# A change to a kernel

A Trainium2 kernel in raw Bass. Each change is traced through the code before it is run; then its result is given, and at the end why.

## The inputs

From the reference program:

~~~python
kernel_name = 'mk_adaln_attn_ffn_d1_seqx_r8_9083c5'
~~~

The reference program's inputs, by name, type and shape:

~~~text
x: float32 [64, 32, 128]
cond_1024: float32 [64, 128]
mask_Bx1x1xS_ff0: float32 [64, 1, 1, 32]
L0_cond_c_attn_w: float32 [128, 384]
L0_cond_c_attn_b: float32 [384]
L0_cond_c_proj_w: float32 [128, 128]
L0_cond_c_proj_b: float32 [128]
L0_cond_uk_w: float32 [128, 128]
L0_cond_uk_b: float32 [128]
L0_cond_uv_w: float32 [128, 128]
L0_cond_uv_b: float32 [128]
L0_attn_q_proj_w: float32 [128, 128]
L0_attn_k_proj_w: float32 [128, 128]
L0_attn_v_proj_w: float32 [128, 128]
L0_attn_b_proj_w: float32 [4, 128]
L0_attn_q_conv_w: float32 [128, 4]
L0_attn_k_conv_w: float32 [128, 4]
L0_attn_v_conv_w: float32 [128, 4]
L0_attn_fir_short_w: float32 [4, 32, 7]
L0_attn_fir_long_w: float32 [4, 32, 31]
L0_attn_alpha: float32 [4, 1]
L0_attn_gmix_w1: float32 [256, 128]
L0_attn_gmix_b1: float32 [256]
L0_attn_gmix_w2: float32 [16, 256]
L0_attn_gmix_b2: float32 [16]
L0_attn_o_norm_w: float32 [32]
L0_attn_o_proj_w: float32 [128, 128]
L0_cond2_WQ_w: float32 [128, 1024]
L0_cond2_WQ_b: float32 [1024]
L0_cond2_WK_w: float32 [128, 1024]
L0_cond2_WK_b: float32 [1024]
L0_cond2_WV_w: float32 [128, 1024]
L0_cond2_WV_b: float32 [1024]
L0_cond2_WO_w: float32 [1024, 128]
L0_cond2_WO_b: float32 [128]
L0_ffn_router_w: float32 [8, 128]
L0_ffn_router_b: float32 [8]
L0_ffn_fc1_w: float32 [8, 512, 128]
L0_ffn_fc1_b: float32 [8, 512]
L0_ffn_fc2_w: float32 [8, 128, 512]
L0_ffn_fc2_b: float32 [8, 128]
L0_ffn_layer_scale: float32 [8, 128]
~~~

## The kernel

This version passes the check below. Parts that the changes do not touch are left out, as marked.

~~~python
import numpy as np
import concourse.bass as bass
from concourse import mybir
from contextlib import ExitStack
NB, L, D = 64, 32, 128
N = NB * L
P = 128
T = N // P
J = P // L
CH = 4
NC = N // CH
H1, D1 = 16, 8
G1 = 4
K1 = L + 1
H2, D2 = 4, 32
# ... lines 16 to 22 left out
TH, NH = T // 2, N // 2
# ... lines 24 to 47 left out
def program(nc, xT, w, cst, mask, fc1, fc2, xscr, yscr, nscr, vscr, uscr, zscr, out):
    fp32, i32 = mybir.dt.float32, mybir.dt.int32
    ALU, ACT, AX = mybir.AluOpType, mybir.ActivationFunctionType, mybir.AxisListType
# ... lines 51 to 53 left out
    with ctx:
        def sb(name, cols, parts=P, dt=fp32):
            return ctx.enter_context(nc.sbuf_tensor(name, [parts, cols], dt))
        def sem(name):
            return ctx.enter_context(nc.semaphore(name))
        W = sb("W", WW)
        Cn = sb("Cn", CW)
        XT = sb("XT", N)
        hT = sb("hT", N)
        Z2 = sb("Z2", T * P, 64)
        kimg = sb("kimg", NB)
# ... lines 65 to 67 left out
        SM = sb("SM", 2464)
        AR = sb("AR", AREA)
        PS = ctx.enter_context(nc.psum_tensor("PS", [P, 8, 512], fp32))
        def wt(name, a=0, b=None):
            o, n = wo[name]
            return W[:, o + a:o + (n if b is None else b)]
        def cs(name, a=0, b=None):
            o, n = co[name]
            return Cn[:, o + a:o + (n if b is None else b)]
# ... lines 77 to 84 left out
        def br(at, n):
            return AR[:, AREA_A + at:AREA_A + at + n]
        def bank(i, cols=512, at=0):
            return PS[:, i, at:at + cols]
        Qd = ar(0, 4096).rearrange("p (g n) -> p g n", g=G1)
        K0 = ar(4096, 1056).rearrange("p (g t k) -> p g t k", g=G1, t=TH)
# ... lines 91 to 108 left out
        pre = [br(1120 * i, 1120).rearrange("p (b l) -> p b l", b=NB // 2) for i in range(3)]
        qkv = [br(3360 + NH * i, NH) for i in range(3)]
        qkv3 = [x.rearrange("p (b l) -> p b l", b=NB // 2) for x in qkv]
        sqr = [br(0, NH), br(NH, NH)]
        g1T = br(0, 2 * NH).rearrange("p (m n) -> p m n", m=2)
        fl = br(2240, NH).rearrange("p (b l) -> p b l", b=NB // 2)
        O = br(3360, NH).rearrange("p (t h c) -> p t h c", t=TH, h=H2)
        OS = br(4384, NH).rearrange("p (t h c) -> p t h c", t=TH, h=H2)
        OT = br(5408, NH)
        VB = br(6432, NH).rearrange("p (h t c) -> p h t c", h=H2, t=TH)
# ... lines 119 to 125 stand in the diff
        UT = br(12576, NH).rearrange("p (h t c) -> p h t c", h=H2, t=TH)
        GA = br(13600, 2048).rearrange("p (h t n) -> p h t n", h=H2, t=TH)
        BR = br(15648, 4096).rearrange("p (t r h c) -> p t r h c", t=TH, r=4, h=H2)
        beta, nk, nq, cf1, cf2 = (small(TH * H2).rearrange("p (h t) -> p h t", h=H2) for _ in range(5))
        gate, mu, sd, bmx = (small(TH * 16).rearrange("p (t r h) -> p t r h", t=TH, r=4) for _ in range(4))
# ... lines 131 to 170 left out
        s_x = [sem(f"x{c}_in") for c in range(CH)]
        s_img, s_imgsb = sem("img_ps"), sem("img_sb")
        s_qp, s_kp, s_qsw, s_ksw = sem("q_ps"), sem("k_ps"), sem("q_swz"), sem("k_swz")
        s_zero, s_k00 = sem("zeroed"), sem("k_img_slot")
        s_vie, s_z1p, s_z1 = sem("vie"), sem("z1_ps"), sem("z1_sb")
        s_ak, s_ak3, s_z2p, s_z2s, s_z2d, s_z2 = sem("ak_ps"), sem("ak_sb"), sem("z2_ps"), sem("z2_sb"), sem("z2_dram"), sem("z2_in")
        s_mk = sem("mask_sum")
        a_kx, a_s, a_s1, a_mx, a_s3, a_p, a_pn, a_xr = (sem(f"a_{n}") for n in ("kx", "s", "s1", "mx", "s3", "p", "pn", "xr"))
        a_pie, a_t, a_pt, a_v, a_vt, a_vx, a_pv, a_at, a_h, a_hs = (
            sem(f"a_{n}") for n in ("pie", "t", "pt", "v", "vt", "vx", "pv", "at", "h", "hs"))
# ... lines 181 to 189 stand in the diff
             "q qs k ks kx t ts s s1 mx s3 p pn ptc pie ptd pit pits pv at y ys yt ytm lg zero").split())
# ... lines 191 to 194 left out
        d_ga = [sem(f"d_ga{c}") for c in range(CH)]
        block = ctx.enter_context(nc.Block())
        USES = []
        for half in range(2):
# ... lines 199 to 202 left out
        def use(half, name, n=0):
            i = USES.index((half, name, n))
            return 6 + i % 2, b_full[i % 2], b_free[i % 2], i // 2 + 1
        def await_full(eng, *u):
            b, full, _, n = use(*u)
            eng.wait_ge(full, n)
            return b
        def await_freed(eng, *u):
            _, _, free, n = use(*u)
            eng.wait_ge(free, n)
        def freed(ins, *u):
            ins.then_inc(use(*u)[2], 1)
# ... lines 215 to 275 left out
        def _(pool):
            mv = mask.rearrange("(t j) k -> j t k", j=J)
            pool.memset(Mk[:, :, :], 0.0).then_inc(s_mk, 1)
            pool.memset(Qd, 0.0).then_inc(s_zero, 1)
            pool.wait_ge(s_mk, 1)
            for j in range(J):
                pool.dma_start(Mk[32 * j:32 * j + 32, :, 1:K1], mv[j:j + 1].broadcast_to([32, T, L])).then_inc(s_am, 16)
            pool.wait_ge(s_c, 16)
            pool.wait_ge(s_imgsb, 2)
            pool.tensor_tensor(vie, vimg[:, :].rearrange("p (b o) -> p b o", o=1).broadcast_to([P, NB, H1]),
                               cs("hm16").rearrange("p (o h) -> p o h", o=1).broadcast_to([P, NB, H1]), ALU.mult).then_inc(s_vie, 1)
            pool.wait_ge(s_am, 16 * J)
# ... lines 288 to 296 stand in the diff
                                   hm4, ALU.mult).then_inc(a_kx, 1)
            def repeat(t):
                pool.wait_ge(s_x[t // 4], 16)
                if t >= 1:
                    pool.wait_ge(a_v, t)
                pool.tensor_copy(Xr, XT[:, t * P:(t + 1) * P].rearrange("p (j o n) -> p j o n", j=J, o=1).broadcast_to([P, J, 4, L])).then_inc(a_xr, 1)
            def shift(t):
                pool.wait_ge(a_mx, t + 1)
                pool.tensor_tensor(S2[:, t % 2], S2[:, t % 2], mx1[:, t % 2].rearrange("p (h o) -> p h o", o=1).broadcast_to([P, H1, K1]),
                                   ALU.subtract).then_inc(a_s3, 1)
# ... lines 307 to 312 left out
            def tile1(t):
                if t < T:
                    expand(t)
                    repeat(t)
                if 1 <= t <= T:
                    values(t - 1)
                    shift(t - 1)
            def q_sum(half):
                for i in range(1, 4):
# ... lines 322 to 324 left out
                    pool.tensor_tensor(qkv3[0], qkv3[0], prod[i % 2], ALU.add).then_inc(b_qa, 1)
            def v_scaled(half):
                pool.wait_ge(b_coef, half + 1)
                for c in range(2):
                    await_freed(pool, half, f"vt{c}")
                if half:
                    pool.wait_ge(b_solved, 1)
                pool.tensor_tensor(VB, BR[:, :, 2].rearrange("p t h c -> p h t c"),
                                   cf1.rearrange("p h (t o) -> p h t o", o=1).broadcast_to([P, H2, TH, D2]), ALU.mult).then_inc(b_vb, 1)
            def couplings(half):
# ... lines 335 to 353 stand in the diff
                    v = BR[:, 4 * g:4 * g + 4, 0:1]
                    pool.tensor_tensor(v.rearrange("p t r h c -> p t (r h) c"), v.rearrange("p t r h c -> p t (r h) c"),
                                       gate[:, 4 * g:4 * g + 4, 0:1].rearrange("p t r (h o) -> p t (r h) o", o=1).broadcast_to([P, 4, H2, D2]), ALU.mult).then_inc(b_mixp, 1)
            def zero3():
                pool.wait_ge(a_h, T)
                pool.wait_ge(a_s, T)
                pool.memset(kx3, 0.0).then_inc(c_zero, 1)
                pool.memset(Zt, 0.0).then_inc(d_zt, 1)
            def shift3(t):
                pool.wait_ge(c_mx, t + 1)
                pool.tensor_tensor(Sc, Sc, mx3.rearrange("p (h o) -> p h o", o=1).broadcast_to([P, H3, K3]), ALU.subtract).then_inc(c_s3, 1)
            def diag3(t):
# ... lines 366 to 368 left out
                pool.tensor_tensor(PTd, PTc.rearrange("p (h o q) -> p h o q", h=H3, o=1).broadcast_to([P, H3, 2, L]),
                                   cs("jm2").rearrange("p (o i u) -> p o i u", o=1, u=1).broadcast_to([P, H3, 2, L]), ALU.mult).then_inc(c_ptd, 1)
            def tile3(t):
                if t >= 1:
                    diag3(t - 1)
                if t < T:
# ... lines 375 to 381 stand in the diff
                    piece(0)
# ... lines 383 to 404 left out
                                            in_offset=bass.IndirectOffsetOnAxis(ap=gI[:, s * T + t:s * T + t + 1], axis=0)).then_inc(d_ga[t // 4], 16)
# ... lines 406 to 431 stand in the diff
                    pe.wait_ge(s_z1, t // 4 - 1)
                ins = mm(PS[0:64, 6 + (t // 4) % 2, (t % 4) * P:(t % 4 + 1) * P], vie[:, J * t:J * t + J, :], wt("cproj"), start=True, stop=True)
# ... lines 434 to 442 left out
            def image_output(r):
                pe.wait_ge(s_ak3, 2)
                if r:
                    pe.wait_ge(s_z2s, 1)
                for i in range(8):
                    h = 8 * r + i
                    o = 64 * (h % 2)
                    ins = mm(PS[0:64, 6 + (h % 2), (i // 2) * P:(i // 2 + 1) * P], av3[o:o + 64, (h // 2) * NB:(h // 2 + 1) * NB],
                             wt("wo3", (h // 2) * P, (h // 2 + 1) * P)[o:o + 64], start=True, stop=True)
# ... lines 452 to 459 stand in the diff
                             Kx[:, t % 2, g].rearrange("p h k -> p (h k)"), start=True, stop=True)
                ins.then_inc(a_s, 1)
            def v_rows(t):
                pe.wait_ge(a_xr, t + 1)
# ... lines 464 to 470 stand in the diff
                ins.then_inc(a_v, 1)
            def turn(t):
# ... lines 473 to 479 left out
                pe.transpose(PS[0:64, 4, 0:P], Pie1[:, t % 2].rearrange("p j h -> p (j h)"), ident).then_inc(a_t, 1)
# ... lines 481 to 490 left out
            def project(t):
                pe.wait_ge(a_at, t + 1)
                mm(PS[:, 4, P:2 * P], Z1[:, t, :], PiT1[0:64, t % 2], start=True, stop=False)
# ... lines 494 to 502 stand in the diff
                    weigh(t - 2)
                    project(t - 2)
                if 1 <= t <= T:
                    turn(t - 1)
# ... lines 507 to 511 left out
            def filled(ins, half, name, n=0):
# ... lines 513 to 519 stand in the diff
                        pe.wait_ge(a_hs, 4 * n + 4)
                        b = take(half, name, c)
                        filled(mm(bank(b), wt(name + "pT"), hT[:, n * NC:(n + 1) * NC], start=True, stop=True), half, name, c)
            def v_turn(half):
# ... lines 524 to 535 left out
            def norms(half):
# ... lines 537 to 542 left out
            def gram(half, name, lhs, rhs):
                for h in range(H2):
                    b = take(half, name, h)
                    for t in range(TH):
                        for f in range(2):
                            c0 = t * P + 64 * f
# ... lines 549 to 557 stand in the diff
                    m, c = n // 2, n % 2
                    b = take(half, "g1", n)
                    filled(mm(bank(b), wt("gw1T", m * P, (m + 1) * P), hT[:, (2 * half + c) * NC:(2 * half + c + 1) * NC], start=True, stop=True), half, "g1", n)
                for n in (2, 3):
                    await_freed(pe, half, "g1", n)
# ... lines 563 to 567 left out
            def filters_turn(half):
# ... lines 569 to 576 left out
            def read_out(half):
# ... lines 578 to 586 left out
            def out_proj(half):
                for c in range(2):
                    pe.wait_ge(b_on, 2 * half + c + 1)
# ... lines 590 to 593 left out
                for c in range(2):
                    await_freed(pe, half, "ot", c)
                    b = take(half, "op", c)
                    filled(mm(bank(b), wt("opT"), OT[:, c * NC:(c + 1) * NC], start=True, stop=True), half, "op", c)
# ... lines 598 to 605 stand in the diff
                    pe.wait_ge(c_ys, t)
                pe.transpose(PS[0:64, 4, 0:P], Pie3.rearrange("p j h -> p (j h)"), ident).then_inc(c_pit, 1)
# ... lines 608 to 640 left out
            def turn3(t):
                pe.wait_ge(c_ys, t + 1)
                pe.transpose(bank(5, P), YT, ident)
                mm(bank(5, E, P), YT, wt("rwT"), start=True, stop=True).then_inc(c_yt, 1)
            def tile3(t):
                if t < T:
                    if t % (T // CH) == 0:
                        await_freed(pe, t // TH, "op", t // 4 % 2)
# ... lines 649 to 660 stand in the diff
                    scores3(t)
                if t >= 1:
                    output3(t - 1)
                    turn3(t - 1)
            image_values()
            for t in range(TH):
                tile1(t)
# ... lines 668 to 684 stand in the diff
                tile3(t)
# ... lines 686 to 688 left out
            mm(bank(2, 2 * T * E), cs("ones"), ohf, start=True, stop=True).then_inc(d_cum, 1)
# ... lines 690 to 723 left out
        def _(act):
            A = act.activation
            act.wait_ge(s_w, 16)
# ... lines 727 to 741 stand in the diff
                if t >= 2:
                    act.wait_ge(a_pie, t - 1)
                A(P1[:, t % 2].rearrange("p h k -> p (h k)"), S2[:, t % 2].rearrange("p h k -> p (h k)"), ACT.Exp).then_inc(a_p, 1)
            def turned(t):
# ... lines 746 to 748 left out
                A(PT1[:, t % 2].rearrange("p g n -> p (g n)"), bank(2), ACT.Copy).then_inc(a_pt, 1)
                if t >= 2:
                    act.wait_ge(a_h, t - 1)
                A(PiT1[0:64, t % 2], PS[0:64, 4, 0:P], ACT.Copy).then_inc(a_pt, 1)
            def weighed(t):
                act.wait_ge(a_pv, t + 1)
                A(aT1[:, t % 2], bank(5, P), ACT.Copy).then_inc(a_at, 1)
            def projected(t):
# ... lines 757 to 764 stand in the diff
                    weighed(t - 2)
# ... lines 766 to 771 stand in the diff
                act.wait_ge(b_pad, half + 1)
                for i, name in ((2, "v"), (1, "k"), (0, "q")):
                    for c in range(2):
                        b = await_full(act, half, name, c)
                        out_of_bank(pre[i][:, 16 * c:16 * c + 16, 3:PADW], bank(b).rearrange("p (b l) -> p b l", l=L), half, name, c)
            def v_rows_out(half):
                act.wait_ge(b_cv, 2 * half + 1)
                A(qkv[2], qkv[2], ACT.Silu).then_inc(b_silu, 1)
                act.wait_ge(b_cv, 2 * half + 2)
# ... lines 781 to 787 left out
                for c in range(2):
                    b = await_full(act, half, f"vt{c}")
# ... lines 790 to 792 left out
                b = await_full(act, half, "beta")
                freed(A(beta, bank(b, TH * H2).rearrange("p (t h) -> p h t", h=H2), ACT.Sigmoid), half, "beta")
            def squares(half):
                act.wait_ge(b_silu, 3 * half + 3)
                A(sqr[1], qkv[1], ACT.Square).then_inc(b_sq, 1)
                A(sqr[0], qkv[0], ACT.Square).then_inc(b_sq, 1)
# ... lines 799 to 806 stand in the diff
                        A(prod[lag % 2][:, :, 0:L - lag], qkv3[2][:, :, 0:L - lag], ACT.Copy, scale=wt("firs", 6 - lag, 7 - lag)).then_inc(b_fm, 1)
                    else:
                        A(fs, qkv3[2], ACT.Copy, scale=wt("firs", 6, 7)).then_inc(b_fm, 1)
            def gelus(half):
                for n in range(4):
# ... lines 812 to 827 stand in the diff
                A(gate, gate, ACT.Exp).then_inc(b_exp, 1)
            def finish(half):
                act.wait_ge(b_mix, half + 1)
                A(OS, O, ACT.Square).then_inc(b_osq, 1)
                act.wait_ge(b_ors, 2 * half + 1)
                A(oms, oms, ACT.Sqrt).then_inc(b_ors, 1)
                for c in range(2):
# ... lines 835 to 842 stand in the diff
            def softexp3(t):
# ... lines 844 to 847 left out
            def image3s(t):
                act.wait_ge(c_pit, t + 1)
                A(PiT3, PS[0:64, 4, 0:P], ACT.Copy).then_inc(c_pits, 1)
# ... lines 851 to 863 left out
            def tile3(t):
                if t < T:
                    if t == 0:
                        act.wait_ge(c_zero, 1)
                    project3s(t, qs, "bq3", c_q, c_qs)
                if t >= 1:
                    image3s(t - 1)
                if t < T:
                    if t >= 1:
                        act.wait_ge(c_kx, t)
                    project3s(t, kpl, "bk3", c_k, c_ks)
                if t >= 1:
                    weighed3(t - 1)
                if t < T:
                    keys3s(t)
                if t >= 1:
# ... lines 880 to 886 stand in the diff
            act.wait_ge(s_wb, 16)
# ... lines 888 to 893 left out
            for t in range(TH):
                tile1(t)
                if t in (1, 3):
                    r = t // 2
                    act.wait_ge(s_z2p, r + 1)
                    for o in range(2):
# ... lines 900 to 917 stand in the diff
                tile3(t)
# ... lines 919 to 925 left out
        def _(dve):
            chain = [0]
            def link(ins):
# ... lines 929 to 948 stand in the diff
                    dve.scalar_tensor_tensor(out=S2[:, t % 2, 8 * i:8 * i + 8, :], in0=PS[:, i, 0:264].rearrange("p (h k) -> p h k", h=8),
                                             scalar=float(1.0 / np.sqrt(np.float32(D1))),
                                             in1=cs("c01").rearrange("p (o k) -> p o k", o=1).broadcast_to([P, 8, K1]),
                                             op0=ALU.mult, op1=ALU.mult).then_inc(a_s1, 1)
                dve.wait_ge(a_s1, 2 * t + 2)
                link(dve.tensor_tensor(S2[:, t % 2], S2[:, t % 2], Mk[:, t:t + 1, :].broadcast_to([P, H1, K1]), ALU.add))
                dve.tensor_reduce(mx1[:, t % 2], S2[:, t % 2], AX.X, ALU.max).then_inc(a_mx, 1)
# ... lines 956 to 961 left out
            def norm1(t):
# ... lines 963 to 967 left out
                dve.tensor_tensor(Pn1.rearrange("p (h k) -> p h k", h=H1), P1[:, t % 2, :, 1:K1],
                                  rs1.rearrange("p (h o) -> p h o", o=1).broadcast_to([P, H1, L]), ALU.mult).then_inc(a_pn, 1)
# ... lines 970 to 994 stand in the diff
                for name in ("beta", "nk", "nq"):
                    await_freed(dve, half, name)
                dve.reciprocal(nq, nq)
# ... lines 998 to 1009 stand in the diff
                    dve.wait_ge(b_silu, 3 * half + 1)
                    link(dve.tensor_scalar(fl, v, wt("firl", 30, 31), None, ALU.mult))
                for lag in range(max(a, 1), b):
                    ins = dve.scalar_tensor_tensor(out=fl[:, :, lag:L], in0=v[:, :, 0:L - lag], scalar=wt("firl", 30 - lag, 31 - lag),
                                                   in1=fl[:, :, lag:L], op0=ALU.mult, op1=ALU.add)
                    if lag < 30:
                        link(ins)
# ... lines 1017 to 1025 stand in the diff
                    dve.wait_ge(b_pn, 16 * J * (half + 1))
                for j in range(a, b):
                    m = L - 1 - j
                    link(dve.tensor_tensor(tmpU[:, 0:m, :], PN[:, j + 1:L, j:j + 1].broadcast_to([P, m, D2]),
                                           U[:, j:j + 1, :].broadcast_to([P, m, D2]), ALU.mult))
                    ins = dve.tensor_tensor(U[:, j + 1:L, :], U[:, j + 1:L, :], tmpU[:, 0:m, :], ALU.add)
                    if j < L - 2:
                        link(ins)
                    else:
                        ins.then_inc(b_solved, 1)
            def stats(half):
                for name in ("fs", "fl"):
                    for c in range(2):
                        await_freed(dve, half, name, c)
                for g in range(2):
                    t = slice(4 * g, 4 * g + 4)
# ... lines 1042 to 1047 stand in the diff
                    b = await_full(dve, half, "o", n)
                    o = slice(64 * f, 64 * f + 64)
                    freed(dve.tensor_tensor(BR[o, 4 * c:4 * c + 4, 3], PS[o, b, :].rearrange("p (t h c) -> p t h c", t=4, h=H2),
                                            nq[o, :, 4 * c:4 * c + 4].rearrange("p h (t u) -> p t h u", u=1).broadcast_to([64, 4, H2, D2]), ALU.mult), half, "o", n)
                for n in range(2, 4):
# ... lines 1053 to 1066 stand in the diff
                link(dve.tensor_scalar(bmx, bmx, 1.0 / 3.0, None, ALU.mult))
                al = wt("alphar").rearrange("p (o u h) -> p o u h", o=1, u=1).broadcast_to([P, TH, 4, H2])
# ... lines 1069 to 1072 left out
                dve.tensor_tensor(gate, gate, bc(lmx), ALU.subtract).then_inc(b_ee, 1)
            def mixed(half):
                bc = lambda x: x.rearrange("p t (o h) -> p t o h", o=1).broadcast_to([P, TH, 4, H2])
                dve.wait_ge(b_exp, half + 1)
# ... lines 1077 to 1123 left out
            def norm3(t):
# ... lines 1125 to 1132 left out
                dve.tensor_tensor(Pie3, sm3.rearrange("p (o h) -> p o h", o=1).broadcast_to([P, J, H3]),
                                  cs("jm4").rearrange("p (j o) -> p j o", o=1).broadcast_to([P, J, H3]), ALU.mult).then_inc(c_pie, 1)
                dve.wait_ge(c_pn, t + 1)
                if t >= 1:
                    dve.wait_ge(c_ptd, t)
                dve.transpose(PTc, Pn3).then_inc(c_ptc, 1)
# ... lines 1139 to 1155 stand in the diff
                tile1(t)
            dve.wait_ge(s_wb, 16)
            dve.wait_ge(s_z2d, 16)
# ... lines 1159 to 1176 stand in the diff
                tile3(t)
            dve.wait_ge(c_lg, T)
# ... lines 1179 to 1181 left out
            dve.tensor_tensor(LG, LG, eb(lm), ALU.subtract).then_inc(d_ex, 1)
# ... lines 1183 to 1207 left out
            st = lambda x: x.rearrange("p (s t) -> p s t", s=2)
# ... lines 1209 to 1277 left out
def kernel(**inputs):
# ... lines 1279 to 1284 left out
    A, G, S, F = "L0_cond_", "L0_attn_", "L0_cond2_", "L0_ffn_"
# ... lines 1286 to 1318 left out
~~~

## The check

Each version is built for the chip and then run in the instruction-level simulator with its race detector on. The run must end, and the outputs must be finite and agree with the reference within bounds. A version can fail by a data race, a semaphore race, a deadlock, NaN or inf, wrong values, a read of memory that it has not written, or a refusal by the build. The simulator fills memory that was never written with NaN and refuses most reads of bytes that still belong to an earlier tile. The race detector takes semaphore waits and drains, with what follows from them, as order. Queue order serves between TensorE's matmuls and transposes, except in the row-tile case below; on another engine it does not order a compute instruction's write after an earlier compute instruction's read, whatever the distance. It also counts as data races, when nothing orders them, two engines on one PSUM bank and 32-partition quadrant, reads included; two matmuls from different row tiles of one tiling mode into one bank and quadrant; and two Pool instructions in which different Q7 cores both read or both write the same 16 partitions, the cores being counted from each operand's start partition. A wait on an engine's compute instruction covers its earlier compute instructions. Most reads of SBUF or PSUM bytes last written under another tensor's name are refused, padding included.

## Change 1, to the kernel above

~~~diff
--- before.py
+++ after.py
@@ -119,7 +119,8 @@
         PN = br(6432, NH).rearrange("p (i k) -> p i k", i=L)
         U = br(7456, NH).rearrange("p (i c) -> p i c", i=L)
         prod = [br(8480 + NH * i, NH).rearrange("p (b l) -> p b l", b=NB // 2) for i in range(2)]
-        DV = br(8480, 2 * NH).rearrange("p (s n) -> p s n", s=4)
+        DV = br(8480, 3 * NH).rearrange("p (t r c) -> p t r c", t=TH, r=3)
+        DD = br(2240, NH).rearrange("p (t h c) -> p t h c", t=TH, h=H2)
         fs = br(10528, NH).rearrange("p (b l) -> p b l", b=NB // 2)
         GN = br(11552, 2048).rearrange("p (h t n) -> p h t n", h=H2, t=TH)
         tmpU = br(11552, 31 * L).rearrange("p (i c) -> p i c", i=31)
@@ -181,9 +182,9 @@
         ch_v, ch_a = sem("dve_chain"), sem("act_chain")
         b_full, b_free = [sem(f"b_full{i}") for i in range(2)], [sem(f"b_free{i}") for i in range(2)]
         (b_pad, b_cv, b_silu, b_qm, b_qa, b_sq, b_coef, b_vb, b_gsc, b_vd, b_u0, b_nd, b_pn, b_solved, b_ud,
-         b_fm, b_fa, b_fl, b_st, b_dev, b_dsq, b_std, b_stds, b_ee, b_exp, b_wts, b_mixp, b_mix, b_osq, b_ors, b_on,
+         b_fm, b_fa, b_fl, b_st, b_dev, b_dd, b_ddsq, b_dsq, b_std, b_stds, b_ee, b_exp, b_wts, b_mixp, b_mix, b_osq, b_ors, b_on,
          b_utm) = (sem(f"b_{n}") for n in (
-             "pad cv silu qm qa sq coef vb gsc vd u0 nd pn solved ud fm fa fl st dev dsq std stds ee exp wts "
+             "pad cv silu qm qa sq coef vb gsc vd u0 nd pn solved ud fm fa fl st dev dd ddsq dsq std stds ee exp wts "
              "mixp mix osq ors on utm").split())
         (c_q, c_qs, c_k, c_ks, c_kx, c_t, c_ts, c_s, c_s1, c_mx, c_s3, c_p, c_pn, c_ptc, c_pie, c_ptd, c_pit, c_pits, c_pv, c_at,
          c_y, c_ys, c_yt, c_ytm, c_lg, c_zero) = (sem(f"c_{n}") for n in (
@@ -288,9 +289,9 @@
             pool.tensor_tensor(Mk[:, :, :], Mk[:, :, :], cs("nonc").rearrange("p (o k) -> p o k", o=1).broadcast_to([P, T, K1]), ALU.add).then_inc(s_mk, 1)
             hm4 = cs("hm4").rearrange("p (o h u) -> p o h u", o=1, u=1).broadcast_to([P, G1, 4, K1])
             def expand(t):
-                if t % TH == 0:
-                    pool.wait_ge(s_k00, 16 * (t // TH + 1))
-                    pool.wait_ge(s_ksw, 16 * (t // TH + 1))
+                if t % 4 == 0:
+                    pool.wait_ge(s_k00, 16 * (t // 4 + 1))
+                    pool.wait_ge(s_ksw, 16 * (t // 4 + 1))
                 if t >= 2:
                     pool.wait_ge(a_s, t - 1)
                 pool.tensor_tensor(Kx[:, t % 2], K0[:, :, t % TH, :].rearrange("p g (o k) -> p g o k", o=1).broadcast_to([P, G1, 4, K1]),
@@ -335,19 +336,17 @@
                 for h in range(H2):
                     await_freed(pool, half, "gn", h)
                     pool.tensor_tensor(GN[:, h], GN[:, h], cf2[:, h].rearrange("p (t o) -> p t o", o=1).broadcast_to([P, TH, 64]), ALU.mult).then_inc(b_gsc, 1)
-            def short_sum(half):
-                for lag in range(1, 7):
+            def short_sum(half, a, b):
+                for lag in range(a, b):
                     pool.wait_ge(b_fm, 7 * half + lag + 1)
                     if lag > 1:
                         pool.wait_ge(b_fa, 6 * half + lag - 1)
                     pool.tensor_tensor(fs[:, :, lag:L], fs[:, :, lag:L], prod[lag % 2][:, :, 0:L - lag], ALU.add).then_inc(b_fa, 1)
             def deviations(half):
-                for i in range(TH):
-                    pool.wait_ge(b_st, 2 * half + i // 4 + 1)
-                    if i >= 4:
-                        pool.wait_ge(b_std, TH * half + i - 3)
-                    pool.tensor_tensor(DV[:, i % 4].rearrange("p (r c) -> p r c", c=D2), BR[:, i].rearrange("p r h c -> p (r h) c"),
-                                       mu[:, i].rearrange("p r (h o) -> p (r h) o", o=1).broadcast_to([P, 16, D2]), ALU.subtract).then_inc(b_dev, 1)
+                pool.wait_ge(b_st, half + 1)
+                for t in range(TH):
+                    pool.tensor_tensor(DV[:, t].rearrange("p r (h c) -> p (r h) c", h=H2), BR[:, t, 0:3].rearrange("p r h c -> p (r h) c"),
+                                       mu[:, t, 0:3].rearrange("p r (h o) -> p (r h) o", o=1).broadcast_to([P, 12, D2]), ALU.subtract).then_inc(b_dev, 1)
             def mix(half):
                 pool.wait_ge(b_wts, half + 1)
                 for g in range(2):
@@ -375,7 +374,8 @@
                     shift3(t)
             for t in range(TH + 1):
                 tile1(t)
-            PIECES = ((), (q_sum,), (), (v_scaled, couplings), (short_sum,), (), (), (deviations,))
+            PIECES = ((), (q_sum,), (lambda h: short_sum(h, 1, 3),), (v_scaled, couplings, lambda h: short_sum(h, 3, 5)),
+                      (lambda h: short_sum(h, 5, 7),), (), (deviations,), ())
             for i, pieces in enumerate(PIECES):
                 tile1(TH + 1 + i)
                 for piece in pieces:
@@ -406,26 +406,17 @@
         @block.tensor
         def _(pe):
             mm = pe.matmul
-            def q_proj(half):
-                if half:
-                    pe.wait_ge(a_s1, T)
-                for c in range(2):
-                    n = 2 * half + c
-                    pe.wait_ge(s_x[n], 16)
-                    ins = mm(bank(c), wt("wqkv", 0, D), XT[:, n * NC:(n + 1) * NC], start=True, stop=True)
-                ins.then_inc(s_qp, 1)
-            def k_proj(half):
-                if half:
-                    pe.wait_ge(s_qsw, 32)
-                for c in range(2):
-                    n = 2 * half + c
-                    ins = mm(bank(c if half else 2 + c), wt("wqkv", D, 2 * D), XT[:, n * NC:(n + 1) * NC], start=True, stop=True)
-                ins.then_inc(s_kp, 1)
+            def q_proj(n):
+                pe.wait_ge(s_x[n], 16)
+                mm(bank(n if n < 2 else 6), wt("wqkv", 0, D), XT[:, n * NC:(n + 1) * NC], start=True, stop=True).then_inc(s_qp, 1)
+            def k_proj(n):
+                mm(bank(2 + n if n < 2 else 7), wt("wqkv", D, 2 * D), XT[:, n * NC:(n + 1) * NC], start=True, stop=True).then_inc(s_kp, 1)
             pe.wait_ge(s_w, 16)
             mm(bank(4, NB), wt("ukT"), wt("condT"), start=True, stop=True)
             mm(bank(4, NB, NB), wt("uvT"), wt("condT"), start=True, stop=True).then_inc(s_img, 1)
-            q_proj(0)
-            k_proj(0)
+            for n in range(2):
+                q_proj(n)
+                k_proj(n)
             pe.wait_ge(s_vie, 1)
             for t in range(T):
                 if t % 4 == 0 and t >= 8:
@@ -452,8 +443,10 @@
                 ins.then_inc(s_z2p, 1)
             def scores(t):
                 pe.wait_ge(a_kx, t + 1)
-                pe.wait_ge(s_qsw, 16 * (t // TH + 1))
-                if t % TH:
+                pe.wait_ge(s_qsw, 16 * (t // 4 + 1))
+                if t == 0:
+                    pe.wait_ge(s_qsw, 32)
+                else:
                     pe.wait_ge(a_s1, 2 * t)
                 for g in range(G1):
                     ins = mm(PS[:, g // 2, (g % 2) * 132:(g % 2 + 1) * 132], Qd[:, g, (t % TH) * P:(t % TH + 1) * P],
@@ -464,7 +457,7 @@
                 if t >= 1:
                     pe.wait_ge(a_vt, t)
                 if t == 0:
-                    pe.wait_ge(s_ksw, 16)
+                    pe.wait_ge(s_ksw, 32)
                 for j in range(J):
                     ins = mm(PS[:, 3, j * P:(j + 1) * P], Xr[:, j].rearrange("p o n -> p (o n)"),
                              wt("wqkv", 2 * D, 3 * D), start=True, stop=True)
@@ -494,9 +487,15 @@
                 mm(PS[:, 4, P:2 * P], wt("cproj"), aT1[:, t % 2], start=False, stop=True).then_inc(a_h, 1)
             def tile1(t):
                 if t < T:
-                    if t == TH:
-                        q_proj(1)
-                        k_proj(1)
+                    if t in (5, 8):
+                        n = 2 if t == 5 else 3
+                        if n == 2:
+                            pe.wait_ge(s_z2s, 2)
+                        else:
+                            pe.wait_ge(s_qsw, 48)
+                            pe.wait_ge(s_ksw, 48)
+                        q_proj(n)
+                        k_proj(n)
                     scores(t)
                     v_rows(t)
                 if t >= 2:
@@ -513,7 +512,8 @@
                 ins.then_inc(use(half, name, n)[1], 1)
             def proj(half):
                 if half == 0:
-                    pe.wait_ge(s_z2s, 2)
+                    pe.wait_ge(s_qsw, 64)
+                    pe.wait_ge(s_ksw, 64)
                 for i, name in ((2, "v"), (1, "k"), (0, "q")):
                     for c in range(2):
                         n = 2 * half + c
@@ -549,9 +549,10 @@
                             ins = mm(PS[64 * f:64 * f + 64, b, 64 * t:64 * t + 64], lhs[32 * h:32 * h + 32, c0:c0 + 64],
                                      rhs[32 * h:32 * h + 32, c0:c0 + 64], start=True, stop=True)
                     filled(ins, half, name, h)
-            def grams(half):
+            def couplings(half):
                 pe.wait_ge(b_silu, 3 * half + 3)
                 gram(half, "gn", qkv[1], qkv[1])
+            def readings(half):
                 gram(half, "ga", qkv[1], qkv[0])
             def gates(half):
                 for n in range(4):
@@ -598,8 +599,11 @@
             def proj3(t, name, done):
                 x = XT[:, t * P:(t + 1) * P]
                 for c in range(C3):
+                    if name == "wk3" and c % 4 == 0:
+                        pe.wait_ge(c_qs, 2 * t + 1 + c // 4)
                     ins = mm(PS[:, c // 4, (c % 4) * P:(c % 4 + 1) * P], wt(name, c * P, (c + 1) * P), x, start=True, stop=True)
-                ins.then_inc(done, 1)
+                    if c % 4 == 3:
+                        ins.then_inc(done, 1)
             def image3(t):
                 pe.wait_ge(c_pie, t + 1)
                 if t >= 1:
@@ -649,12 +653,9 @@
                     if t >= 1:
                         pe.wait_ge(c_ts, 2 * t)
                     proj3(t, "wq3", c_q)
+                    proj3(t, "wk3", c_k)
                 if t >= 1:
                     image3(t - 1)
-                if t < T:
-                    pe.wait_ge(c_qs, 2 * t + 2)
-                    proj3(t, "wk3", c_k)
-                if t >= 1:
                     weigh3(t - 1)
                 if t < T:
                     keys3(t)
@@ -668,17 +669,17 @@
                 if t in (1, 3):
                     image_output(t // 2)
             tile1(TH)
-            PIECES = (proj, v_turn, norms, grams, gates, filters_turn, None, read_out)
-            for i, piece in enumerate(PIECES):
+            PIECES = ((proj,), (v_turn,), (norms,), (couplings,), (readings,), (gates, filters_turn), (), (read_out,))
+            for i, pieces in enumerate(PIECES):
                 tile1(TH + 1 + i)
-                if piece:
+                for piece in pieces:
                     piece(0)
             tile1(T + 1)
             out_proj(0)
             pe.wait_ge(s_z2, 16)
-            for i, piece in enumerate(PIECES):
+            for i, pieces in enumerate(PIECES):
                 tile3(i)
-                if piece:
+                for piece in pieces:
                     piece(1)
             out_proj(1)
             for t in range(TH, T + 1):
@@ -727,15 +728,15 @@
             act.wait_ge(s_img, 1)
             A(kimg[:, :], bank(4, NB), ACT.Identity, bias=wt("ukb")).then_inc(s_imgsb, 1)
             A(vimg[:, :], bank(4, NB, NB), ACT.Identity, bias=wt("uvb")).then_inc(s_imgsb, 1)
-            def k_swizzle(half):
-                act.wait_ge(s_kp, half + 1)
-                b = 0 if half else 2
-                kps = PS[:, b:b + 2, :].rearrange("p c (t j n) -> p c t j n", j=J, n=L)
-                if half:
-                    act.wait_ge(a_kx, TH)
+            def k_swizzle(n):
+                act.wait_ge(s_kp, n + 1)
+                kps = bank(2 + n if n < 2 else 7).rearrange("p (t j n) -> p t j n", j=J, n=L)
+                if n >= 2:
+                    act.wait_ge(a_kx, 4 * (n - 1))
+                s = 4 * (n % 2)
                 for g in range(G1):
                     for j in range(J):
-                        A(K0[32 * j:32 * j + 32, g, :, 1:K1].rearrange("p (c t) n -> p c t n", c=2), kps[32 * g:32 * g + 32, :, :, j, :], ACT.Identity,
+                        A(K0[32 * j:32 * j + 32, g, s:s + 4, 1:K1], kps[32 * g:32 * g + 32, :, j, :], ACT.Identity,
                           bias=wt("bk1")[32 * g:32 * g + 32]).then_inc(s_ksw, 1)
             def softexp(t):
                 act.wait_ge(a_s3, t + 1)
@@ -757,8 +758,6 @@
                 act.wait_ge(a_h, t + 1)
                 A(hT[:, t * P:(t + 1) * P], bank(4, P, P), ACT.Identity, bias=wt("cpb")).then_inc(a_hs, 1)
             def tile1(t):
-                if t == TH:
-                    k_swizzle(1)
                 if 1 <= t <= T:
                     softexp(t - 1)
                 if t >= 2:
@@ -766,6 +765,8 @@
                     projected(t - 2)
                 if 1 <= t <= T:
                     turned(t - 1)
+                if t in (5, 8):
+                    k_swizzle(2 if t == 5 else 3)
             def out_of_bank(dst, src, *u, func=ACT.Copy, **kw):
                 freed(A(dst, src, func, **kw), *u)
             def inputs(half):
@@ -799,8 +800,8 @@
                 for name, x in (("nk", nk), ("nq", nq)):
                     b = await_full(act, half, name)
                     freed(A(x, bank(b, TH * H2).rearrange("p (t h) -> p h t", h=H2), ACT.Sqrt), half, name)
-            def short_taps(half):
-                for lag in range(7):
+            def short_taps(half, a, b):
+                for lag in range(a, b):
                     if lag >= 3:
                         act.wait_ge(b_fa, 6 * half + lag - 2)
                     if lag:
@@ -812,16 +813,22 @@
                     m, c = n // 2, n % 2
                     b = await_full(act, half, "g1", n)
                     freed(A(g1T[:, m, c * NC:(c + 1) * NC], bank(b), ACT.Gelu, bias=wt("gb1", m, m + 1)), half, "g1", n)
+                b = await_full(act, half, "g2")
+                freed(A(gate.rearrange("p t r h -> p (t r h)"), bank(b, TH * H1), ACT.Copy), half, "g2")
             def rows_out(half):
                 for r, name in ((0, "fs"), (1, "fl")):
                     for c in range(2):
                         b = await_full(act, half, name, c)
                         freed(A(BR[:, 4 * c:4 * c + 4, r].rearrange("p t h c -> p t (h c)"), bank(b).rearrange("p (t n) -> p t n", n=P), ACT.Copy), half, name, c)
             def variances(half):
-                for i in range(TH):
-                    act.wait_ge(b_dev, TH * half + i + 1)
-                    A(DV[:, i % 4], DV[:, i % 4], ACT.Square).then_inc(b_dsq, 1)
-                act.wait_ge(b_std, TH * (half + 1))
+                for t in range(TH):
+                    act.wait_ge(b_dev, TH * half + t + 1)
+                    A(DV[:, t], DV[:, t], ACT.Square).then_inc(b_dsq, 1)
+            def delta_variance(half):
+                for g in range(2):
+                    act.wait_ge(b_dd, 2 * half + g + 1)
+                    A(DD[:, 4 * g:4 * g + 4], DD[:, 4 * g:4 * g + 4], ACT.Square).then_inc(b_ddsq, 1)
+                act.wait_ge(b_std, half + 1)
                 A(sd, sd, ACT.Sqrt, scale=1.0 / (D2 - 1)).then_inc(b_stds, 1)
             def gate_exp(half):
                 act.wait_ge(b_ee, half + 1)
@@ -835,8 +842,9 @@
                     b = await_full(act, half, "ot", c)
                     freed(A(OT[:, c * NC:(c + 1) * NC], bank(b), ACT.Copy, scale=wt("onw")), half, "ot", c)
             def project3s(t, dst, bias, ready, done):
-                act.wait_ge(ready, t + 1)
                 for c in range(C3):
+                    if c % 4 == 0:
+                        act.wait_ge(ready, 2 * t + 1 + c // 4)
                     ins = A(dst[:, c, :], PS[:, c // 4, (c % 4) * P:(c % 4 + 1) * P], ACT.Identity, bias=wt(bias, c, c + 1))
                     if c % 4 == 3:
                         ins.then_inc(done, 1)
@@ -880,7 +888,8 @@
                     out3(t - 1)
                 if t < T:
                     softexp3(t)
-            k_swizzle(0)
+            for n in range(2):
+                k_swizzle(n)
             for i in range(4):
                 act.wait_ge(s_z1p, i + 1)
                 A(Z1[:, 4 * i:4 * i + 4, :].rearrange("p t c -> p (t c)"), PS[0:64, 6 + i % 2, :], ACT.Copy).then_inc(s_z1, 1)
@@ -900,18 +909,21 @@
                         ins = A(Z2s[:, 8 * r + o:8 * r + 8:2, :], PS[0:64, 6 + o, :].rearrange("p (h c) -> p h c", c=P), ACT.Copy)
                     ins.then_inc(s_z2s, 1)
             tile1(TH)
-            PIECES = ((inputs,), (v_rows_out,), (squares,), (), (short_taps, gelus), (rows_out,), (), (variances,))
+            PIECES = ((inputs,), (v_rows_out,), (squares, lambda h: short_taps(h, 0, 3)), (lambda h: short_taps(h, 3, 5),),
+                      (lambda h: short_taps(h, 5, 7),), (gelus, rows_out), (variances,), ())
             for i, pieces in enumerate(PIECES):
                 tile1(TH + 1 + i)
                 for piece in pieces:
                     piece(0)
             tile1(T + 1)
+            delta_variance(0)
             gate_exp(0)
             finish(0)
             for i, pieces in enumerate(PIECES):
                 tile3(i)
                 for piece in pieces:
                     piece(1)
+            delta_variance(1)
             gate_exp(1)
             finish(1)
             for t in range(TH, T + 1):
@@ -929,20 +941,23 @@
                 chain[0] += 1
                 ins.then_inc(ch_v, 1)
                 dve.wait_ge(ch_v, chain[0])
-            def q_swizzle(half):
-                dve.wait_ge(s_qp, half + 1)
-                qps = PS[:, 0:2, :].rearrange("p c (t j n) -> p c t j n", j=J, n=L)
+            def q_swizzle(n):
+                dve.wait_ge(s_qp, n + 1)
+                qps = bank(n if n < 2 else 6).rearrange("p (t j n) -> p t j n", j=J, n=L)
+                s = n % 2
+                if n >= 2:
+                    dve.wait_ge(a_s, 4 * (n - 1))
                 for g in range(G1):
                     for j in range(J):
-                        dve.tensor_scalar(Qd[32 * j:32 * j + 32, g].rearrange("p (c t j n) -> p c t j n", c=2, j=J, n=L)[:, :, :, j, :],
-                                          qps[32 * g:32 * g + 32, :, :, j, :], wt("bq1")[32 * g:32 * g + 32], None, ALU.add).then_inc(s_qsw, 1)
+                        dve.tensor_scalar(Qd[32 * j:32 * j + 32, g].rearrange("p (s t j n) -> p s t j n", s=2, j=J, n=L)[:, s, :, j, :],
+                                          qps[32 * g:32 * g + 32, :, j, :], wt("bq1")[32 * g:32 * g + 32], None, ALU.add).then_inc(s_qsw, 1)
                 dve.wait_ge(s_imgsb, 2)
-                if half:
-                    dve.wait_ge(a_kx, TH)
+                if n >= 2:
+                    dve.wait_ge(a_kx, 4 * (n - 1))
                 for g in range(G1):
                     for j in range(J):
-                        dve.tensor_copy(K0[32 * j:32 * j + 32, g, :, 0],
-                                        kimg[32 * g:32 * g + 32, :].rearrange("p (s t j) -> p s j t", s=2, j=J)[:, half, j, :]).then_inc(s_k00, 1)
+                        dve.tensor_copy(K0[32 * j:32 * j + 32, g, 4 * s:4 * s + 4, 0],
+                                        kimg[32 * g:32 * g + 32, :].rearrange("p (n t j) -> p n j t", n=CH, j=J)[:, n, j, :]).then_inc(s_k00, 1)
             def mask1(t):
                 dve.wait_ge(a_s, t + 1)
                 for i in range(2):
@@ -970,25 +985,29 @@
                 link(dve.tensor_tensor(sm1, P1[:, t % 2, :, 0], rs1, ALU.mult))
                 dve.tensor_tensor(Pie1[:, t % 2], sm1.rearrange("p (o h) -> p o h", o=1).broadcast_to([P, J, H1]),
                                   cs("jm4").rearrange("p (j o) -> p j o", o=1).broadcast_to([P, J, H1]), ALU.mult).then_inc(a_pie, 1)
-            def tile1(t):
-                if t == TH:
-                    q_swizzle(1)
+            def tile1(t, fill_a=None, fill_b=None):
                 if t < T:
                     mask1(t)
+                if fill_a:
+                    fill_a(0)
+                if t < T:
                     values1(t)
+                if t in (5, 8):
+                    q_swizzle(2 if t == 5 else 3)
                 if 1 <= t <= T:
                     norm1(t - 1)
-            def convolve(half):
-                for i, name in ((2, "v"), (1, "k")):
-                    for c in range(2):
-                        await_freed(dve, half, name, c)
-                    y = qkv3[i]
-                    link(dve.tensor_scalar(y, pre[i][:, :, 0:L], wt("cw" + name, 0, 1), None, ALU.mult))
-                    for k in range(1, 4):
-                        ins = dve.scalar_tensor_tensor(out=y, in0=pre[i][:, :, k:k + L], scalar=wt("cw" + name, k, k + 1), in1=y, op0=ALU.mult, op1=ALU.add)
-                        if k < 3:
-                            link(ins)
-                    ins.then_inc(b_cv, 1)
+                if fill_b:
+                    fill_b(0)
+            def convolve(half, i, name):
+                for c in range(2):
+                    await_freed(dve, half, name, c)
+                y = qkv3[i]
+                link(dve.tensor_scalar(y, pre[i][:, :, 0:L], wt("cw" + name, 0, 1), None, ALU.mult))
+                for k in range(1, 4):
+                    ins = dve.scalar_tensor_tensor(out=y, in0=pre[i][:, :, k:k + L], scalar=wt("cw" + name, k, k + 1), in1=y, op0=ALU.mult, op1=ALU.add)
+                    if k < 3:
+                        link(ins)
+                ins.then_inc(b_cv, 1)
             def zero_pads(half):
                 dve.memset(br(0, 3360).rearrange("p (b l) -> p b l", l=PADW)[:, :, 0:3], 0.0).then_inc(b_pad, 1)
             def coefficients(half):
@@ -998,12 +1017,14 @@
                 link(dve.reciprocal(nk, nk))
                 link(dve.tensor_tensor(cf1, beta, nk, ALU.mult))
                 dve.tensor_tensor(cf2, cf1, nk, ALU.mult).then_inc(b_coef, 1)
-            def couple(half):
-                for G, name, m in ((GN, "gn", "maskn"), (GA, "ga", "maska")):
-                    for h in range(H2):
-                        b = await_full(dve, half, name, h)
-                        freed(dve.tensor_tensor(G[:, h], bank(b).rearrange("p (t n) -> p t n", n=64),
-                                                cs(m).rearrange("p (o n) -> p o n", o=1).broadcast_to([P, TH, 64]), ALU.mult), half, name, h)
+            def couple(half, name, lag=None):
+                G, m = (GN, "maskn") if name == "gn" else (GA, "maska")
+                for h in range(H2):
+                    b = await_full(dve, half, name, h)
+                    freed(dve.tensor_tensor(G[:, h], bank(b).rearrange("p (t n) -> p t n", n=64),
+                                            cs(m).rearrange("p (o n) -> p o n", o=1).broadcast_to([P, TH, 64]), ALU.mult), half, name, h)
+                    if lag:
+                        long_filter(half, lag + 2 * h, lag + 2 * h + 2)
             def long_filter(half, a, b):
                 v = qkv3[2]
                 if a == 0:
@@ -1017,9 +1038,9 @@
                     else:
                         ins.then_inc(b_fl, 1)
             def gate_in(half):
-                b = await_full(dve, half, "g2")
-                freed(dve.tensor_tensor(gate.rearrange("p t r h -> p t (r h)"), bank(b, TH * H1).rearrange("p (t n) -> p t n", t=TH),
-                                        wt("gb2r").rearrange("p (o n) -> p o n", o=1).broadcast_to([P, TH, H1]), ALU.add), half, "g2")
+                await_freed(dve, half, "g2")
+                g = gate.rearrange("p t r h -> p t (r h)")
+                dve.tensor_tensor(g, g, wt("gb2r").rearrange("p (o n) -> p o n", o=1).broadcast_to([P, TH, H1]), ALU.add)
             def solve(half, a, b):
                 if a == 0:
                     dve.wait_ge(b_u0, 16 * J * (half + 1))
@@ -1042,6 +1063,12 @@
                     x = BR[:, t, 0:3].rearrange("p t r h c -> p t (r h) c")
                     dve.tensor_reduce(bmx[:, t, 0:3].rearrange("p t r h -> p t (r h)"), x, AX.X, ALU.max)
                     link(dve.tensor_reduce(mu[:, t, 0:3].rearrange("p t r h -> p t (r h)"), x, AX.X, ALU.add))
+                dve.tensor_scalar(mu[:, :, 0:3], mu[:, :, 0:3], 1.0 / D2, None, ALU.mult).then_inc(b_st, 1)
+            def spreads(half):
+                dve.wait_ge(b_dsq, TH * (half + 1))
+                for g in range(2):
+                    t = slice(4 * g, 4 * g + 4)
+                    dve.tensor_reduce(sd[:, t, 0:3].rearrange("p t r h -> p t (r h)"), DV[:, t].rearrange("p t r (h c) -> p t (r h) c", h=H2), AX.X, ALU.add)
             def delta_stats(half):
                 for n in range(4):
                     c, f = n // 2, n % 2
@@ -1053,14 +1080,16 @@
                     await_freed(dve, half, "o", n)
                 for g in range(2):
                     t = slice(4 * g, 4 * g + 4)
-                    dve.tensor_reduce(bmx[:, t, 3], BR[:, t, 3], AX.X, ALU.max)
                     link(dve.tensor_reduce(mu[:, t, 3], BR[:, t, 3], AX.X, ALU.add))
-                    dve.tensor_scalar(mu[:, t], mu[:, t], 1.0 / D2, None, ALU.mult).then_inc(b_st, 1)
+                    link(dve.tensor_scalar(mu[:, t, 3], mu[:, t, 3], 1.0 / D2, None, ALU.mult))
+                    dve.tensor_tensor(DD[:, t], BR[:, t, 3], mu[:, t, 3].rearrange("p t (h o) -> p t h o", o=1).broadcast_to([P, 4, H2, D2]),
+                                      ALU.subtract).then_inc(b_dd, 1)
+                dve.tensor_reduce(bmx[:, :, 3], BR[:, :, 3], AX.X, ALU.max)
             def mixture(half):
-                for i in range(TH):
-                    dve.wait_ge(b_dsq, TH * half + i + 1)
-                    dve.tensor_reduce(sd[:, i], DV[:, i % 4].rearrange("p (r h c) -> p r h c", r=4, h=H2), AX.X, ALU.add).then_inc(b_std, 1)
-                dve.wait_ge(b_st, 2 * half + 2)
+                for g in range(2):
+                    dve.wait_ge(b_ddsq, 2 * half + g + 1)
+                    ins = dve.tensor_reduce(sd[:, 4 * g:4 * g + 4, 3], DD[:, 4 * g:4 * g + 4], AX.X, ALU.add)
+                ins.then_inc(b_std, 1)
                 link(dve.tensor_tensor(bmx, mu, bmx, ALU.add))
                 dve.wait_ge(b_stds, half + 1)
                 link(dve.tensor_tensor(bmx, bmx, sd, ALU.add))
@@ -1139,17 +1168,23 @@
             def logits3(t):
                 dve.wait_ge(c_ytm, t + 1)
                 dve.tensor_tensor(LG[:, t], bank(5, E, P), wt("rbr"), ALU.add).then_inc(c_lg, 1)
-            def tile3(t):
+            def tile3(t, fill_a=None, fill_b=None):
                 if t < T:
                     keys3(t)
+                if fill_a:
+                    fill_a(1)
+                if t < T:
                     mask3(t)
+                if fill_b:
+                    fill_b(1)
                 if t >= 1:
                     logits3(t - 1)
                 if t < T:
                     norm3(t)
             dve.wait_ge(s_w, 16)
             dve.wait_ge(s_zero, 1)
-            q_swizzle(0)
+            for n in range(2):
+                q_swizzle(n)
             dve.wait_ge(s_c, 16)
             dve.wait_ge(s_mk, 2)
             for t in range(TH):
@@ -1159,18 +1194,25 @@
             dve.wait_ge(s_z1, 4)
             zero_pads(0)
             tile1(TH)
-            pieces = (lambda h: convolve(h), lambda h: long_filter(h, 0, 11), lambda h: (long_filter(h, 11, 22), coefficients(h)),
-                      lambda h: (couple(h), long_filter(h, 22, 31)), lambda h: (gate_in(h), solve(h, 0, 5)), lambda h: solve(h, 5, 13),
-                      lambda h: solve(h, 13, L - 1), lambda h: (stats(h), delta_stats(h)))
-            for i, piece in enumerate(pieces):
-                tile1(TH + 1 + i)
-                piece(0)
+            PIECES = {3: (lambda h: couple(h, "gn", 20),), 4: (lambda h: couple(h, "ga"),), 6: (stats, gate_in), 7: (spreads, delta_stats)}
+            FILLS = ((lambda h: convolve(h, 2, "v"), lambda h: convolve(h, 1, "k")),
+                     (lambda h: long_filter(h, 0, 6), lambda h: long_filter(h, 6, 11)),
+                     (lambda h: long_filter(h, 11, 17), lambda h: (long_filter(h, 17, 20), coefficients(h))),
+                     (lambda h: long_filter(h, 28, 31), None),
+                     (lambda h: solve(h, 0, 3), lambda h: solve(h, 3, 6)),
+                     (lambda h: solve(h, 6, 10), lambda h: solve(h, 10, 15)),
+                     (lambda h: solve(h, 15, 21), lambda h: solve(h, 21, L - 1)))
+            for i in range(TH):
+                tile1(TH + 1 + i, *(FILLS[i - 1] if i else ()))
+                for piece in PIECES.get(i, ()):
+                    piece(0)
             for rest in (mixture, mixed, normalise, residual):
                 rest(0)
             zero_pads(1)
-            for i, piece in enumerate(pieces):
-                tile3(i)
-                piece(1)
+            for i in range(TH):
+                tile3(i, *(FILLS[i - 1] if i else ()))
+                for piece in PIECES.get(i, ()):
+                    piece(1)
             for rest in (mixture, mixed, normalise, residual):
                 rest(1)
             for t in range(TH, T + 1):
~~~

### Trace

1. Hunks in order.
- `DV` grows to `br(8480, 3*NH)`, columns 8480..11552; `DD` is new at 2240..3264.
- Semaphores `b_dd` and `b_ddsq` are added.
- `expand` waits per four tiles.
- `short_sum` is split; `deviations` covers r 0..2 only.
- `q_proj`/`k_proj` go per chunk n, using banks 0/1, 2/3, then 6/7; the `scores`, `v_rows` and `proj` waits follow.
- `grams` splits into `couplings` and `readings`.
- `proj3`/`project3s` signal per bank, and wk3 moves ahead of `image3`.
- ACT takes over the g2 evacuation; the swizzles go per chunk.
- `short_taps` is split; `variances` is split, with a new `delta_variance`.
- DVE gets fills inside its tiles; `stats`, `spreads`, `delta_stats` and `mixture` are regrouped.

2. Chunk swizzles. Each n gives 16 increments on s_qsw, s_ksw and s_k00. `scores(0)` waits 16 then 32, so banks 0 and 1 are both read out before they are overwritten. `v_rows(0)` waits s_ksw 32, which covers banks 2 and 3. At t=5, `pe.wait_ge(s_z2s, 2)` frees banks 6 and 7. At t=8 the waits are 48 and 48. `proj(0)` waits 64 and 64 before the rotation takes the two banks. `scores(8)` needs 48, from n=2 at t=5; `scores(12)` needs 64, from n=3 at t=8. The values agree.

3. Does a swizzle overwrite live rows? n=2 writes the `Qd` slots of tiles 0..3 after a_s>=4, and `K0` slots 0..3 after a_kx>=4. n=3 waits 8 and 8. The view `(s t j n)` with s=2, j=4, n=32 gives t=4, so [32,4,32] meets [32,4,32]. `kimg` as `(n t j)` gives 4 by 4 by 4. In DVE `tile1(8)`, `mask1(8)` comes before the swizzle, but needs only 48. No cycle.

4. wk3 ahead of `image3`. Bank 0 is rewritten after `c_qs` reaches 2t+1, bank 1 after 2t+2. ACT runs `project3s(qs)` first in its tile, so PE's wait does not depend on `image3(t-1)`. c_q and c_k rise by two per tile if C3 is 8, which the existing 2t+2 count on c_qs supports, and `2*t+1+c//4` fits. The bodies of `weigh3` and `keys3` are left out.

5. `DV` against `fs` (10528..11552) and `prod`. Pool writes `DV` after b_st. `stats` first awaits the freed fs and fl banks, which follow PE's transposes, and those need the finished `fs`. In half 1, ACT rewrites `fs` and `prod` after `delta_variance(0)` waited b_std, which covers DVE's `spreads`. `tmpU` starts at 11552, exactly where `DV` ends. Clean.

6. `DD` over `fl` and `pre[2]`. `fl` is read by PE before its banks are freed, and `stats` has awaited them. `g1T` ends at 2048, `O` starts at 3360. `zero_pads(1)` comes after linked operations of `mixture`, which cover the DD reductions. Shapes: `DD[:, t]` is [P,4,4,32], matching `BR[:, t, 3]`.

7. Rotation order. PE still takes gn, ga, g1, g2, fs, fl in the earlier order. ACT frees g2 before `rows_out`, so the second fs bank can be filled. `gate` in half 1 is written after ACT's `finish(0)` waited b_mix. `gate_in` awaits g2 before its in-place add.

8. Fill ranges. Long filter: 0-6, 6-11, 11-17, 17-20, 20-28 inside `couple` in steps of two, 28-31. Solve: 0-3, 3-6, 6-10, 10-15, 15-21, 21-31. Both are contiguous. ACT's `short_taps(3,5)` needs b_fa 1 and 2, given by Pool's `short_sum(1,3)` one piece earlier; lags 5 and 6 need 3 and 4, from the next piece. Pool's `couplings` needs gn freed by DVE after tile 3, and PE fills gn at the same index. In tile3, `mask3(1)` waits behind the v `convolve`, whose input ACT freed before its own `tile3(1)`. No cycle appears.

9. Variance handshake. `b_st` is one per half, and Pool waits half+1. b_dev and b_dsq are eight per half. `b_dd` rises twice, and ACT waits 2*half+g+1. `b_std` rises once, on the last `sd` reduction, and ACT's Sqrt waits half+1. `spreads` reads [P,4,12,32] into [P,4,12]. All consistent.

10. Does everything `mixture` reads have an ordered writer? `mu[:, :, 3]` is scaled under `link`. The r 0..2 parts of `bmx` precede links in `stats`. The last line of `delta_stats` is `dve.tensor_reduce(bmx[:, :, 3], BR[:, :, 3], AX.X, ALU.max)`, with no increment and no link. It stands after the second `b_dd` increment.

11. What separates it from `link(dve.tensor_tensor(bmx, mu, bmx, ALU.add))`? DVE waits b_ddsq 2*half+1 and 2*half+2. ACT reached those from the two b_dd increments, both issued ahead of the `bmx` reduction, so neither wait covers it. Two `sd` reductions run between; the second increments b_std, but DVE does not wait on it. The next waits, the one in the add's own `link` and then b_stds, follow the add. The removed `dve.wait_ge(b_st, 2 * half + 2)` had covered the old reductions, which then preceded the increment.

12. Could queue order serve? The Trainium skill's VectorE page says the drain does not make a same-engine read after a write safe, and that a semaphore or one intervening DVE operation removed the stale read when measured. The chip would thus probably read the right values across the two reductions. The detector, however, takes waits and drains as order, and the visible DVE dependencies otherwise carry `link` or an own-semaphore wait. What the detector grants a read after write at a distance of two operations is not fully settled by the text.

13. Forecast. The chunk projections, bank rotation, buffer overlays and fills close. The open pair is the unlinked `bmx[:, :, 3]` reduction against the read and rewrite of `bmx` in `mixture`, ordered by no semaphore in either half. A data race is the likeliest first failure; if the detector accepts the two intervening operations, the version should pass.

Verdict before the run: it fails with a data race (chance of passing: 42 in 100).

### Result

The version failed with a data race.

~~~text
RaceCondition: Single-core race (core 0)
READ(SM) without proper synchronization with prior op WRITE(SM) which is DVE instruction #421, but this READ is only synchronized with DVE instructions through #420.
Prior Instruction I-6165 : DVE TensorReduce out=[dt.float32@SM_set+620:[[2464, 128], [16, 8], [1, 4]]] in=[dt.float32@AR_set+31232:[[34944, 128], [512, 8], [32, 4], [1, 32]]] op=AluOpType.max axis=AxisListType.X 
Current Instruction I-6170 : DVE TensorTensor out=[dt.float32@SM_set+608:[[2464, 128], [1, 128]]] in=[dt.float32@SM_set+352:[[2464, 128], [1, 128]], dt.float32@SM_set+608:[[2464, 128], [1, 128]]] op=AluOpType.add  update:S[dve_chain]++1
~~~

## Trying a fix

Steps 10 and 11 already found this pair. I-6165, DVE instruction #421, is the unlinked `bmx[:, :, 3]` reduction (`SM_set+620`, 16 by 4 elements); I-6170 is the `bmx, mu, bmx` add of `mixture`, reading 128 columns from `SM_set+608`, synchronized only through #420. The patch gives the reduction its own completion wait.

~~~diff
--- before.py
+++ after.py
@@ -1085,5 +1085,5 @@
                     dve.tensor_tensor(DD[:, t], BR[:, t, 3], mu[:, t, 3].rearrange("p t (h o) -> p t h o", o=1).broadcast_to([P, 4, H2, D2]),
                                       ALU.subtract).then_inc(b_dd, 1)
-                dve.tensor_reduce(bmx[:, :, 3], BR[:, :, 3], AX.X, ALU.max)
+                link(dve.tensor_reduce(bmx[:, :, 3], BR[:, :, 3], AX.X, ALU.max))
             def mixture(half):
                 for g in range(2):
~~~

`link` increments `ch_v` on the reduction and waits for it before `mixture` starts, in both halves. That wait depends on no other engine, so it adds no cycle, and `chain` adjusts the later counts. `gate_in` and the other reductions are covered by links or semaphores that follow them. The main risk is a second fault hidden so far, most of all in left-out users of the moved PSUM banks or in the later half-1 overlays. Chance of passing: 77 in 100.

The patched version passed the check.

The pass confirms that the one `link` closes the reported race and that no second fault showed in either half. It cures the fault and keeps the whole change; DVE now waits for this reduction before `mixture`. One correction: the "16 by 4 elements" given above for the reduction is wrong, since `[16, 8], [1, 4]` is 8 by 4, with 16 the step between tiles. The patched version was not run on a chip.

## Why change 1 failed

The check's rule decides: on DVE, a read of what an earlier DVE instruction wrote needs a wait or a drain that reaches the writer, and two later DVE operations do not supply that order. Formerly the linked `mu` reduction and the awaited `b_st` followed the `bmx` write. On a chip, the Trainium skill's VectorE page calls the drain alone unsafe, but one intervening operation removed the stale reads measured; two intervene here, so harm is unlikely.

The trace in hindsight. The forecast was right, and for the right cause: steps 10 and 11 decided it. Recounted: `DV` ends at 8480 + 3072 = 11552; each swizzle gives 4 × 4 = 16 increments; `couple` covers lags 20 to 27, the half-open range that step 8 writes as 20-28.

Step 12 left open whether two intervening operations satisfy the detector; the result settles that they do not. Steps 2 to 9 reported no other fault, and the patched version, which differs by the one `link`, keeps those changes and passes the check. Step 4 leaned on the left-out bodies of `weigh3` and `keys3` and on a conditional value of C3.

To carry over. When a change moves a write on an engine other than TensorE behind the increment that used to order it before a later read on the same engine, check that another wait or a drain covers that write before its reader. Intervening operations on the DVE queue did not count for this detector.
